# A change to a kernel

A Trainium2 kernel in raw Bass. Each change is traced through the code before it is run; then its result is given, and at the end why.

## The inputs

The reference program's inputs, by name, type and shape:

~~~text
x: float32 [100000, 64]
src: int32 [25000]
dst: int32 [25000]
edge_attr_64: float32 [25000, 64]
L0_gnn_gate_w: float32 [128, 1]
L0_gnn_gate_b: float32 [1]
L1_gnn_W1: float32 [64, 128]
L1_gnn_as1: float32 [2, 64]
L1_gnn_ad1: float32 [2, 64]
L1_gnn_b1: float32 [128]
L1_gnn_W2: float32 [128, 128]
L1_gnn_as2: float32 [2, 64]
L1_gnn_ad2: float32 [2, 64]
L1_gnn_b2: float32 [64]
L2_gnn_beta: float32 [1]
L3_gnn_Wl: float32 [64, 64]
L3_gnn_bl: float32 [64]
L3_gnn_Wn: float32 [64, 64]
L3_gnn_bn: float32 [64]
~~~

## The kernel

This version passes the check below. Parts that the changes do not touch are left out, as marked.

~~~python
from contextlib import ExitStack
import concourse.bass as bass
from concourse import mybir
F32 = mybir.dt.float32
I32 = mybir.dt.int32
BF16 = mybir.dt.bfloat16
ALU = mybir.AluOpType
ACT = mybir.ActivationFunctionType
AX = mybir.AxisListType.X
NODES, EDGES, D, H = 100000, 25000, 64, 2
P = 125
NJ = NODES // P
ROWS = EDGES + NODES
J = EDGES // P
NC = 8
# ... lines 16 to 18 left out
U = 2
# ... lines 20 to 22 left out
W1ROW, W2ROW = D + 5, 2 * D + 4
NW = W2ROW + 4 + D
# ... lines 25 to 34 left out
    def link(self, ins):
        self.n += 1
        ins.then_inc(self.sem, 1)
        self.eng.wait_ge(self.sem, self.base + self.n)
def pairs(eng, chunks, body, chain=None):
    before = chain.n if chain else 0
# ... lines 41 to 66 left out
    before = chain.n if chain else 0
# ... lines 68 to 76 left out
    if chain:
        chain.base, chain.n = 0, total + (pairs_n - 3) * per
    body(pairs_n, False, True, True)
    body(pairs_n + 1, False, False, True)
def build(nc, x, src, dst, edge_attr, gate_w, gate_b, W1, as1, ad1, b1, W2, as2, ad2, b2, beta, Wl, bl, Wn, bn, out):
    ctx = ExitStack()
    with ctx:
        def sb(name, shape, dt=F32):
            return ctx.enter_context(nc.sbuf_tensor(name, shape, dt))
        def sem(name):
            return ctx.enter_context(nc.semaphore(name))
        def sems(names):
            return [sem(n) for n in names.split()]
        ident = sb("ident", [128, 128])
        eps = sb("eps", [128, 1])
        eps8 = sb("eps8", [128, 1])
        w1_dup = sb("w1_dup", [128, 128])
        w1_t = sb("w1_t", [128, D])
        w1_t_diag = sb("w1_t_diag", [128, 128])
        w2_ext = sb("w2_ext", [128, 132])
# ... lines 97 to 112 stand in the diff
        att_tmp = sb("att_tmp", [128, 4, D])
        wn_diag = sb("wn_diag", [128, 128])
        wl_diag = sb("wl_diag", [128, 128])
# ... lines 116 to 122 stand in the diff
        bn_row = sb("bn_row", [1, D])
        bn_all = sb("bn_all", [P, D])
        bl_row = sb("bl_row", [1, D])
        gw = sb("gw", [P, 2, D])
        gb = sb("gb", [P, 1])
        beta_all = sb("beta_all", [P, 1])
        banks = ctx.enter_context(nc.psum_tensor("banks", [128, 8, 512], F32))
        bank = [banks[:, i, :] for i in range(8)]
        s_v, s_g = sems("s_v s_g")
        v = Chain(nc.vector, s_v)
        pool = Chain(nc.gpsimd, s_g)
        X1 = nc.dram_tensor("x1_rows", [ROWS, W1ROW], F32).ap()
        H2 = nc.dram_tensor("h2_rows", [ROWS, W2ROW], F32).ap()
        X2 = nc.dram_tensor("x2_rows", [ROWS, D], F32).ap()
        X3 = nc.dram_tensor("x3_rows", [ROWS, D], F32).ap()
        NORM = nc.dram_tensor("norm_rows", [NODES, 2], F32).ap()
        PLACES = nc.dram_tensor("edge_places", [2, EDGES], I32).ap()
        ED = nc.dram_tensor("x1_mixed_edge_rows", [EDGES, 2 * D], F32).ap()
        EP = nc.dram_tensor("edge_projections", [EDGES, D], F32).ap()
        SORTED = nc.dram_tensor("sorted_pairs", [2, SORT], I32).ap()
        def plane(name, dt=F32):
            return sb(name, [P, J], dt)
        def plane_all(name, dt=F32):
            t = sb(name, [PALL, J], dt)
            return t[0:PALL, :], t[0:P, :]
        A = sb("edge_rows", [PALL, J * (W1ROW + D)])
        def rows_of(at, width, parts=P):
            return A[0:parts, at:at + J * width].rearrange("p (j w) -> p j w", w=width)
        src_i_all, src_i = plane_all("src_i", I32)
        dst_i_all, dst_i = plane_all("dst_i", I32)
        scat_i_all, scat_i = plane_all("scat_i", I32)
        src_scat_i_all, src_scat_i = plane_all("src_scat_i", I32)
        key_i_all, key_i = plane_all("key_i", I32)
        dst_place_i_all, dst_place_i = plane_all("dst_place_i", I32)
        norm_d = plane("norm_d")
        norm_s_all, norm_s = plane_all("norm_s")
        src_place_i_all, src_place_i = norm_s_all.bitcast(I32), norm_s.bitcast(I32)
        col_i_all, col_i = src_i_all, src_i
        xs_all, xd_all = rows_of(0, D, PALL), rows_of(J * D, D, PALL)
        xs, xd = rows_of(0, D), rows_of(J * D, D)
        own4 = sb("own4", [P, J, 4])
# ... lines 164 to 170 stand in the diff
        def gather(g, to, table, idx, done, cols=range(J)):
            for j in cols:
                g.indirect_dma_start(out=to[:, j, :], out_offset=None, in_=table,
                                     in_offset=bass.IndirectOffsetOnAxis(ap=idx[:, j:j + 1], axis=0)).then_inc(done, 16)
        dens_selfs = sb("dens_selfs", [P, 4 * J])
        dens = [dens_selfs[:, h * J:h * J + J] for h in range(2)]
        selfs = [dens_selfs[:, (2 + h) * J:(3 + h) * J] for h in range(2)]
        bounds = {}
        def last_row(g, rows):
            if rows not in bounds:
                bounds[rows] = g.to_reg(rows - 1)
            return bounds[rows]
        def scatter(g, table, frm, idx, cols, done):
            for j in range(cols):
                g.indirect_dma_start(out=table, out_offset=bass.IndirectOffsetOnAxis(ap=idx[:, j:j + 1], axis=0),
                                     in_=frm[:, j, :] if len(frm.shape) == 3 else frm[:, j:j + 1], in_offset=None,
                                     bounds_check=last_row(g, table.shape[0]), oob_is_err=False).then_inc(done, 16)
        ALL = 16 * J
        s_ends, s_gx = sems("s_ends s_gx")
        s_made, s_const, s_w, s_wd, s_w1sb, s_mixp, s_pads = sems("s_made s_const s_w s_wd s_w1sb s_mixp s_pads")
        loads = [
            (w1_dup[0:D, :], W1), (w1_dup[D:128, :], W1),
            (w2_ext[:, 0:128], W2), (out_w[0:D, :], Wn),
            (att1[:, 0:2, :], as1.unsqueeze(0).to_broadcast([128, H, D])),
            (att1[:, 2:4, :], ad1.unsqueeze(0).to_broadcast([128, H, D])),
            (att2[:, 0:2, :], as2.unsqueeze(0).to_broadcast([128, H, D])),
            (att2[:, 2:4, :], ad2.unsqueeze(0).to_broadcast([128, H, D])),
            (b1_col[:, :], b1.unsqueeze(1)), (b2_row[:, :], b2.unsqueeze(0)), (bn_row[:, :], bn.unsqueeze(0)),
            (bn_all[:, :], bn.unsqueeze(0).to_broadcast([P, D])),
            (bl_row[:, :], bl.unsqueeze(0)),
            (gw[:, :, :], gate_w.rearrange("(s f) o -> o s f", s=2).to_broadcast([P, 2, D])),
            (gb[:, :], gate_b.unsqueeze(0).to_broadcast([P, 1])),
            (beta_all[:, :], beta.unsqueeze(0).to_broadcast([P, 1])),
        ]
        with nc.Block() as block:
            @block.sync
            def _(sp):
                sp.wait_ge(s_pads, 1)
                sp.dma_start(src_i[:, :], edges_of(src)).then_inc(s_ends, 16)
                sp.dma_start(dst_i[:, :], edges_of(dst)).then_inc(s_ends, 16)
                for to, frm in loads:
                    sp.dma_start(to, frm).then_inc(s_w, 16)
                sp.wait_ge(s_made, 1)
                for h in range(2):
                    half = slice(h * D, h * D + D)
# ... lines 216 to 230 stand in the diff
                pool.link(g.affine_select(out=ident[:, :], in_=ident[:, :], compare_op=ALU.not_equal, fill=1.0,
                                          base=0, pattern=[[-1, 128]], channel_multiplier=1))
                g.memset(eps[:, :], EPS)
                g.memset(eps8[:, :], 1e-8).then_inc(s_const, 1)
                g.wait_ge(s_ends, 2 * 16)
                gather(g, xs_all, x, src_i_all, s_gx, range(START[0]))
            @block.vector
            def _(dve):
                for t in (src_i_all, dst_i_all, key_i_all, src_place_i_all):
                    done = dve.memset(t, 0)
                done.then_inc(s_pads, 1)
                for t in (scat_i_all, src_scat_i_all):
# ... lines 243 to 249 stand in the diff
                def centre(rows, m):
                    v.link(dve.tensor_reduce(row_mean[0:rows, :], m, AX, ALU.add))
                    v.link(dve.tensor_scalar(row_mean[0:rows, :], row_mean[0:rows, :], 1.0 / D, None, ALU.mult))
                    v.link(dve.tensor_scalar(m, m, row_mean[0:rows, :], None, ALU.subtract))
                for k in range(4):
                    part = slice((k % H) * D, (k % H) * D + D)
                    v.link(dve.tensor_tensor(att_tmp[:, k, :], w1_dup[:, part], att1[:, k, :], ALU.mult))
                v.link(dve.tensor_reduce(wa[:, :], att_tmp[:, :, :], AX, ALU.add))
                for h in range(2):
                    half = slice(h * D, h * D + D)
                    dve.tensor_copy(wa_pair[half, 4 * h:4 * h + 4], wa[half, :])
                for k in range(4):
                    part = slice((k % H) * D, (k % H) * D + D)
                    v.link(dve.tensor_tensor(att_tmp[:, k, :], w2_ext[:, part], att2[:, k, :], ALU.mult))
                v.link(dve.tensor_reduce(w2_ext[:, 128:132], att_tmp[:, :, :], AX, ALU.add))
                for h in range(H):
                    centre(128, w2_ext[:, h * D:h * D + D])
                v.link(dve.tensor_tensor(w2_mean[:, :], w2_ext[:, 0:D], w2_ext[:, D:128], ALU.add))
                v.link(dve.tensor_scalar(w2_mean[:, :], w2_mean[:, :], 0.5, None, ALU.mult))
                dve.wait_ge(s_mixp, 1)
                v.link(dve.tensor_copy(w1_t[:, :], bank[0][:, 0:D]))
                for h in range(H):
                    half = slice(h * D, h * D + D)
                    done = dve.tensor_copy(w1_t_diag[half, half], w1_t[half, :])
                done.then_inc(s_w1sb, 1)
                dve.wait_ge(s_mixp, 2)
                y_cols = slice(W2ROW + 4, NW)
                v.link(dve.tensor_copy(heads_w[:, :], bank[3][:, 0:W2ROW]))
                v.link(dve.tensor_copy(node_w[0:D, 0:W2ROW], bank[1][0:D, 0:W2ROW]))
                v.link(dve.tensor_copy(node_w[0:D, W2ROW:W2ROW + 4], wa[0:D, :]))
                v.link(dve.tensor_tensor(node_w[0:D, y_cols], bank[1][0:D, W2ROW:W2ROW + D], ident[0:D, 0:D], ALU.add))
                centre(D, node_w[0:D, y_cols])
                v.link(dve.tensor_tensor(out_w[0:D, :], out_w[0:D, :], ident[0:D, 0:D], ALU.add))
                centre(D, out_w[0:D, :])
                v.link(dve.memset(bias_row[:, :], 0.0))
                v.link(dve.tensor_copy(bias_row[:, 0:W2ROW], bank[2][0:1, 0:W2ROW]))
                centre(1, b2_row[:, :])
                for cols in (slice(0, D), slice(D, 2 * D)):
                    v.link(dve.tensor_tensor(bias_row[:, cols], bias_row[:, cols], b2_row[:, :], ALU.add))
                v.link(dve.tensor_tensor(bias_row[:, y_cols], bank[2][0:1, W2ROW:W2ROW + D], b2_row[:, :], ALU.add))
# ... lines 290 to 303 stand in the diff
            def _(pe):
                pe.wait_ge(s_w, 16 * len(loads))
                pe.wait_ge(s_const, 1)
                pe.transpose(bank[0][:, 0:D], w1_dup[0:D, :], ident[0:D, 0:D]).then_inc(s_mixp, 1)
                pe.wait_ge(s_w1sb, 1)
                pe.matmul(bank[3][:, 0:W2ROW], w1_t_diag[:, :], w2_ext[:, :], start=True, stop=True)
                for rows, w in ((bank[1][0:D, :], w1_t[:, :]), (bank[2][0:1, :], b1_col[:, :])):
                    pe.matmul(rows[:, 0:W2ROW], w, w2_ext[:, :], start=True, stop=True)
                    done = pe.matmul(rows[:, W2ROW:W2ROW + D], w, w2_mean[:, :], start=True, stop=True)
                done.then_inc(s_mixp, 1)
        def rowbuf(name, width, n=U):
            return [sb(f"{name}{u}", [P, NC, width]) for u in range(n)]
        def rowbuf_all(name, width):
            pair = [sb(f"{name}{u}", [PALL, NC, width]) for u in range(U)]
            return pair, [t[0:P] for t in pair]
        n_in, n_c, n_sq = rowbuf("n_in", D), rowbuf("n_c", D), rowbuf("n_sq", D)
        n_out_all, n_out = rowbuf_all("n_out", D)
        r_h2 = rowbuf("r_h2", W2ROW)
        r_x2_all, r_x2 = rowbuf_all("r_x2", D)
        r_x3, r_x3_all = r_x2, r_x2_all
        n_t = [sb(f"n_t{u}", [128, NC // 2 * P]) for u in range(U)]
# ... lines 325 to 327 left out
        e_dup = [sb(f"e_dup{u}", [P, NC, 2, D]) for u in range(U)]
        NCH = NJ // NC
        def phase(name, names, double=""):
            made = {n: sem(f"s_{name}_{n}") for n in names.split()}
            made.update({n: [sem(f"s_{name}_{n}{u}") for u in range(U)] for n in double.split()})
            return type(name, (), made)
        def flat(t):
            return t.rearrange("p c f -> p (c f)")
        def wide(t, width=D):
            return t.unsqueeze(2).to_broadcast([P, t.shape[1], width])
        def cols3(t):
            return t.rearrange("p (c f) -> p c f", f=D)
        def is_first(i):
            return isinstance(i, int) and i == 0
        def is_at(i, n):
            return isinstance(i, int) and i == n
        def h2_slot(c):
            return bank[4 + c // 3][0:P, c % 3 * W2ROW:c % 3 * W2ROW + W2ROW]
        def rows_dma(sp, to, frm, done):
            for part in (slice(0, SPLIT), slice(SPLIT, P)):
                sp.dma_start(to[part, :], frm[part, :]).then_inc(done, 16)
# ... lines 349 to 366 stand in the diff
            def store(i):
                for u in range(U):
                    sp.wait_ge(sn.terms, 4 * i + 2 * u + 2)
                    rows_dma(sp, node_rows(X1[EDGES:ROWS], i, u, W1ROW), flat(r_x1[u][:, :, :]), sn.x1_out[u])
                    sp.wait_ge(sn.row, 4 * i + 2 * u + 2)
                    rows_dma(sp, node_rows(H2[EDGES:ROWS], i, u, W2ROW), flat(r_h2[u][:, :, :]), sn.h2_out[u])
            def store_x2(i):
                for u in range(U):
                    sp.wait_ge(sn.x2, 2 * i + u + 1)
                    rows_dma(sp, node_rows(X2[EDGES:ROWS], i, u, D), flat(r_x2[u][:, :, :]), sn.x2_out[u])
            def load_next(i):
                for u in range(U):
                    sp.wait_ge(sn.centred, 2 * i + u + 1)
                    load(i + 1, u)
            for u in range(U):
                load(0, u)
            load_next(0)
            load_next(1)
            with nc.sync.Fori(2, NPAIRS - 1) as i:
                store(i - 2)
                load_next(i)
# ... lines 388 to 394 left out
        def nodes_dve(dve):
            def body(i, a, b, c):
# ... lines 397 to 401 left out
                if c:
                    for u in range(U):
                        if not is_at(i, 2):
                            dve.wait_ge(sn.x1_out[u], ROWS_DONE * k)
                        dve.tensor_copy(r_x1[u][:, :, 0:D], x1_in[u][:, :, 0:D]).then_inc(sn.x1_rows, 1)
                if b:
                    for u in range(U):
# ... lines 409 to 413 left out
                        dve.tensor_tensor(x1_in[u][:, :, 0:D], n_c[u][:, :, :], wide(n_r[u][:, :]), ALU.mult).then_inc(sn.x1, 1)
# ... lines 415 to 432 left out
        def nodes_act(act):
            def body(i, a, b, c):
# ... lines 435 to 439 left out
                for u in range(U):
                    if c:
                        act.wait_ge(sn.x1_rows, 2 * k + u + 1)
                        for h in range(2):
                            act.wait_ge(sn.product, 4 * k + 2 * u + h + 1)
                            y = product[h][:, :, :, W2ROW + 4:NW]
                            nc.scalar.copy(half(r_x1[u][:, :, D + 1:W1ROW], h), product[h][:, :, :, W2ROW:W2ROW + 4]).then_inc(sn.terms, 1)
# ... lines 447 to 450 left out
                            nc.scalar.copy(half(e_dup[u][:, :, 0, :], h), y)
                            nc.scalar.copy(half(r_h2[u][:, :, :], h), product[h][:, :, :, 0:W2ROW]).then_inc(sn.row, 1)
                    if b:
                        act.wait_ge(sn.turned, 2 * j + u + 1)
                        transposed_act(u).then_inc(sn.turned_sb, 1)
                if a:
                    for u in range(U):
                        act.wait_ge(sn.centred, 2 * i + u + 1)
                        nc.scalar.activation(flat(n_sq[u][:, :, :]), flat(n_c[u][:, :, :]), ACT.Square, scale=D ** -0.5).then_inc(sn.squares, 1)
                if c:
                    for u in range(U):
                        act.wait_ge(sn.var2, 2 * k + u + 1)
                        nc.scalar.activation(n_sd2[u][:, :], n_var2[u][:, :], ACT.Sqrt, bias=eps[0:P, :]).then_inc(sn.dev2, 1)
            skewed3(nc.scalar, NPAIRS, body)
        def nodes_pe(pe):
            def body(i, a, b, c):
                j, k = i - 1, i - 2
                for u in range(U):
                    if c:
                        pe.wait_ge(sn.turned_sb, 2 * k + u + 1)
# ... lines 471 to 479 stand in the diff
                        transposed_rows(pe, x1_in[u], u).then_inc(sn.turned, 1)
            skewed3(nc.tensor, NPAIRS, body)
        assert ROWS // P // NC % 2
        sx3 = phase("x3", "squares var dev x3", "loaded stored")
        X3CH = ROWS // P // NC
        def x3_sp(sp):
            def load(i, u):
                rows_dma(sp, flat(r_x2[u][:, :, :]), node_rows(X2, i, u, D), sx3.loaded[u])
            def store(i, u):
                rows_dma(sp, node_rows(X3, i, u, D), flat(n_out[u][:, :, :]), sx3.stored[u])
            for u in range(U):
                load(0, u)
            with nc.sync.Fori(1, X3CH // 2) as i:
                for u in range(U):
                    sp.wait_ge(sx3.x3, 2 * i - 1 + u)
                    load(i, u)
                    store(i - 1, u)
            for u in range(U):
                sp.wait_ge(sx3.x3, X3CH - 2 + u)
                if u < X3CH % 2:
# ... lines 500 to 518 left out
        def x3_act(act):
            def body(i, us):
                for u in us:
                    act.wait_ge(sx3.loaded[u], ROWS_DONE * i + ROWS_DONE)
                    nc.scalar.activation(flat(n_sq[u][:, :, :]), flat(r_x2[u][:, :, :]), ACT.Square, scale=D ** -0.5).then_inc(sx3.squares, 1)
# ... lines 524 to 531 left out
        def out_load(sp, i, q):
            for u in range(U):
                if not is_first(i) and not is_at(i, 1):
                    sp.wait_ge(so.turned, 2 * i - 3 + u)
                rows_dma(sp, flat(o_in[q][u][:, :, :]), node_rows(X3[EDGES:ROWS], i, u, D), so_loaded[q][u])
        def out_store(sp, i, q):
            for u in range(U):
                sp.wait_ge(so.row, 2 * i + u + 1)
                rows_dma(sp, node_rows(out, i, u, D), flat(o_out[q][u][:, :, :]), so_stored[q][u])
# ... lines 541 to 551 left out
        def out_pe(pe):
            def body(i, q, a, b):
                if b:
                    for u in range(U):
# ... lines 556 to 559 left out
                        for c in range(NC // 2):
                            done = pe.matmul(y_bank(1 - q, u)[:, c * 128:(c + 1) * 128], n_t[u][:, c * P:(c + 1) * P], wn_pair[:, :],
                                             start=False, stop=c == NC // 2 - 1)
                        done.then_inc(so.y, 1)
                if a:
                    for u in range(U):
                        pe.wait_ge(so_loaded[q][u], ROWS_DONE // 2 * (i - q) + ROWS_DONE)
                        for c in range(NC // 2):
                            done = pe.transpose(bank[5 + u][:, c * P:(c + 1) * P], flat(o_in[q][u][:, 2 * c:2 * c + 2, :]), ident[0:P, 0:P])
                        done.then_inc(so.turned, 1)
            skewed_by_two(nc.tensor, NPAIRS, body)
        def out_act(act):
            def body(i, q, a, b):
                if b:
                    for u in range(U):
                        act.wait_ge(so.y, 2 * i - 1 + u)
                        nc.scalar.activation(flat(n_sq[u][:, :, :]), y_bank(1 - q, u), ACT.Square, scale=D ** -0.5).then_inc(so.squares, 1)
                        if not is_at(i, 1) and not is_at(i, 2):
                            act.wait_ge(so.row, 2 * i - 5 + u)
                        nc.scalar.copy(e_dup[u][:, :, 1 - q, :], cols3(y_bank(1 - q, u))).then_inc(so.copied, 1)
                if a:
                    for u in range(U):
                        act.wait_ge(so.turned, 2 * i + u + 1)
                        nc.scalar.copy(n_t[u][:, :], bank[5 + u][:, 0:NC // 2 * P]).then_inc(so.turned_sb, 1)
# ... lines 584 to 588 left out
        def out_dve(dve, start, end):
            def body(k, q, first):
                at = 4 * k + 2 * q + 1
                for u in range(U):
                    dve.wait_ge(so.squares, at + u)
                    dve.tensor_reduce(n_var[u][:, :], n_sq[u][:, :, :], AX, ALU.add).then_inc(so.var, 1)
                for u in range(U):
                    dve.wait_ge(so.dev, at + u)
# ... lines 597 to 599 left out
                    dve.wait_ge(so.copied, at + u)
# ... lines 601 to 632 left out
        def tall(row):
            return row[:, :].unsqueeze(1).to_broadcast([P, NC, D])
# ... lines 635 to 650 left out
        def transpose_pe(pe, frm, rows, cols):
            crossings["pe"] += 1
            pe.wait_ge(s_tin, crossings["pe"])
            pe.transpose(crossings["bank"][0:cols, 0:rows], frm, ident[0:rows, 0:rows]).then_inc(s_tout, 1)
        def segments_dve(dve):
# ... lines 656 to 662 left out
            transpose_dve(dve, dve.tensor_copy(cross_in[0:P, :], reach_f[:, J - 1:J].to_broadcast([P, 128])))
            v.link(dve.tensor_copy(pass_f_t[:, :], crossings["bank"][:, 0:P]))
            dve.tensor_scalar(pen_f_t[:, :], pass_f_t[:, :], 1.0, -LOW, ALU.subtract, ALU.mult)
            transpose_dve(dve, dve.tensor_copy(cross_in[0:P, :], reach_r[:, 0:1].to_broadcast([P, 128])))
            v.link(dve.tensor_copy(pass_r_t[:, :], crossings["bank"][:, 0:P]))
# ... lines 668 to 674 left out
                transpose_dve(dve, dve.tensor_tensor_scan(crossed[0:n, P - 1::-1], pass_r_t[0:n, ::-1], crossings["bank"][0:n, P - 1::-1], 0.0, ALU.mult, ALU.add))
# ... lines 676 to 681 left out
            v.link(dve.tensor_copy(to, crossings["bank"][0:P, 0:n]))
# ... lines 683 to 685 left out
        def over_segments(dve, kind, ws):
# ... lines 687 to 699 left out
            at, n = 0 if kind == "hold" else J - 1, len(ws)
            for k, w in enumerate(ws):
                done = dve.tensor_copy(ends[:, k:k + 1], w[:, at:at + 1])
            v.link(done)
            carry_dve(dve, ends[:, 0:n], n, kind, carry_in[:, 0:n])
            for k, w in enumerate(ws):
# ... lines 706 to 713 left out
        def scan_rows_dve(dve, rows, features):
            for f in features:
                done = dve.tensor_tensor_scan(rows[:, :, f], cont[:, :], rows[:, :, f], 0.0, ALU.mult, ALU.add)
            v.link(done)
        def sum_rows_dve(dve, rows, carry):
            for f in range(D):
                done = dve.tensor_tensor_scan(rows[:, :, f], cont[:, :], rows[:, :, f], 0.0, ALU.mult, ALU.add)
                if f % SCANS_BETWEEN == SCANS_BETWEEN - 1:
                    v.link(done)
            carry_dve(dve, rows[:, J - 1, :], D, "sum", carry[:, :])
# ... lines 724 to 726 left out
        def repeat_act(to, factors, done=None):
            ins = nc.scalar.copy(to[:, :, 1:SW], factors.unsqueeze(1).to_broadcast([P, FPS, NC]))
# ... lines 729 to 737 left out
        def add_carry(dve, to, rows, carry, i, u, tmp):
            v.link(dve.tensor_tensor(tmp, wide(chunk(reach_f, i, u)), tall(carry), ALU.mult))
            v.link(dve.tensor_tensor(to, chunk(rows, i, u), tmp, ALU.add))
# ... lines 741 to 763 left out
        def sort_sp(sp):
            sp.wait_ge(s_sfill, 1)
            for to, frm in ((ki_srt, PLACES[0]), (di_srt, PLACES[1])):
                sp.dma_start(to[0:FULL, :], frm[0:FULL * SF].rearrange("(p f) -> p f", f=SF)).then_inc(s_sorting, 16)
                sp.dma_start(to[FULL:FULL + 1, 0:EDGES - FULL * SF], frm[FULL * SF:EDGES].unsqueeze(0)).then_inc(s_sorting, 16)
        def sort_store_sp(sp):
            sp.wait_ge(s_sorted, 1)
            for n, frm in enumerate((ki_srt, di_srt)):
                sp.dma_start(SORTED[n].rearrange("(p f) -> p f", f=SF), frm[:, :]).then_inc(s_sorting, 16)
# ... lines 773 to 821 left out
        def sort_pe(pe, part):
            now = 0
            for what, _ in STEPS[part[0]:part[1]]:
                if what == "turn":
                    crossings["pe"] += 1
                    pe.wait_ge(s_tin, crossings["pe"])
                    for h in range(SF // 128):
                        part = slice(h * 128, h * 128 + 128)
                        ins = pe.transpose(bank[0][:, part], k_srt[now][:, part], ident[:, :])
# ... lines 831 to 835 left out
        def load_order(sp, keys, done):
            sp.dma_start(key_i[:, :], edges_of(keys)).then_inc(done, 16)
            sp.dma_start(prev_i[1:P, :], keys[J - 1:EDGES - 1].rearrange("(p j) -> p j", j=J)).then_inc(done, 16)
            sp.dma_start(prev_i[0:1, 1:J], keys[0:J - 1].unsqueeze(0)).then_inc(done, 16)
            sp.dma_start(next_i[0:P - 1, :], keys[1:EDGES - J + 1].rearrange("(p j) -> p j", j=J)).then_inc(done, 16)
            sp.dma_start(next_i[P - 1:P, 0:J - 1], keys[EDGES - J + 1:EDGES].unsqueeze(0)).then_inc(done, 16)
        def order_dve(dve):
            segments_dve(dve)
        def first_ends(dve, place, tmp, at):
            v.link(dve.tensor_tensor(first_end[:, :], reach_f[:, :], last[:, :], ALU.mult))
            v.link(dve.tensor_tensor(tmp, first_end[:, :], place, ALU.mult))
            dve.tensor_reduce(at[:, 0:1], tmp, AX, ALU.add)
            v.link(dve.tensor_reduce(at[:, 1:2], first_end[:, :], AX, ALU.add))
            dve.tensor_copy(first_i[:, :], at[:, 0:1])
            v.link(dve.tensor_scalar(at[:, 1:2], at[:, 1:2], 1.0, -float(FAR), ALU.subtract, ALU.mult))
            v.link(dve.tensor_tensor(at[:, 1:2], at[:, 0:1], at[:, 1:2], ALU.add))
            dve.tensor_copy(first_scat_i[:, :], at[:, 1:2])
# ... lines 853 to 904 left out
        def edge_rows(t, i, u, width):
            return t.rearrange("(p j) f -> p (j f)", p=P)[:, bass.ds((2 * i + u) * NC * width, NC * width)]
# ... lines 907 to 918 left out
        def deviation_act(act, s, i, us, r=0, rounds=1, frm=None):
            for u in us:
                if frm is None:
                    act.wait_ge(s.centred, s.done_turns + turn(i, 1, 0, u, us))
                nc.scalar.activation(flat(n_sq[u][:, :, :]), flat(n_c[u][:, :, :]) if frm is None else frm(u), ACT.Square,
# ... lines 924 to 927 left out
        def transpose_pairs(pe, frm, to):
            for c in range(NC // 2):
                done = pe.transpose(to[:, c * P:(c + 1) * P], flat(frm[:, 2 * c:2 * c + 2, :]), ident[0:P, 0:P])
            return done
        def product_pairs(pe, u, w, to, alone=True):
# ... lines 933 to 935 left out
        def scatter_pass(s, parts):
            def program(g):
                def body(i, us):
                    for rows_ready, table, rows, idx, done in parts:
                        for u in us:
                            g.wait_ge(rows_ready, turn(i, 1, 0, u, us))
                            scatter(g, table, rows[u], idx[:, (2 * i + u) * NC:(2 * i + u + 1) * NC], NC, done[u])
# ... lines 943 to 949 left out
        p_in, p_out = ([flat(t[:, :, :])[:, k * NC * D:(k + 1) * NC * D] for t in r_h2] for k in range(2))
        p_t = [both_x_t[:, u * (NC // 2 * P):(u + 1) * (NC // 2 * P)] for u in range(U)]
# ... lines 952 to 969 left out
        def project_pe(pe):
            def product(i):
# ... lines 972 to 976 left out
                for c in range(NC // 2):
                    done = pe.matmul(bank[6 + u][0:P, c * 128:(c + 1) * 128], p_t[u][:, c * P:(c + 1) * P], wl_diag[:, :], start=False, stop=c == NC // 2 - 1)
                done.then_inc(sp_.y, 1)
            for i in range(ECH):
# ... lines 981 to 984 left out
                for c in range(NC // 2):
                    done = pe.transpose(bank[4 + u][:, c * P:(c + 1) * P], p_in[u][:, c * 128:(c + 1) * 128], ident[0:P, 0:P])
                done.then_inc(sp_.turned, 1)
                if i:
                    product(i - 1)
            product(ECH - 1)
        def project_act(act):
            def row(i):
# ... lines 993 to 995 left out
                nc.scalar.copy(p_out[i % 2], bank[6 + i % 2][0:P, :]).then_inc(sp_.row, 1)
            for i in range(ECH):
                act.wait_ge(sp_.turned, i + 1)
                nc.scalar.copy(p_t[i % 2], bank[4 + i % 2][:, 0:NC // 2 * P]).then_inc(sp_.turned_sb, 1)
# ... lines 1000 to 1004 left out
        def gather_groups(g, to, table, idx):
            for n, (start, end) in enumerate(groups):
# ... lines 1007 to 1012 left out
        fetched = flat(r_x2[0][:, :, :])[:, 0:W1ROW]
        at = 2 * (NC // 2 * P)
        gate_sums = both_x_t[0:P, at:at + D * SW].rearrange("p (f c) -> p f c", c=SW)
        gate_cont = [both_x_t[0:P, at + D * SW + u * FPS * SW:at + D * SW + (u + 1) * FPS * SW].rearrange("p (f c) -> p f c", c=SW) for u in range(U)]
        crossings["bank"] = bank[7]
        with nc.Block() as block:
# ... lines 1019 to 1034 left out
            def _(sp):
                nodes_sp(sp)
                sp.wait_ge(s_places, 4)
                for n, places in enumerate((src_place_i, dst_place_i)):
# ... lines 1039 to 1042 left out
                for i in range(ECH):
                    sp.wait_ge(s0.row, i + 1)
                    rows_dma(sp, edge_rows(X1[0:EDGES], i // 2, i % 2, W1ROW), flat(r_x1[i % 2][:, :, :]), s0.stored[i % 2])
                projected(sp)
            @block.vector
            def _(dve):
# ... lines 1049 to 1057 left out
                def dots(rows, k, to, chunks):
                    for at in range(chunks[0], chunks[1], 2):
                        some = range(at, min(at + 2, chunks[1]))
                        for i in some:
                            done = dve.tensor_tensor(e_dup[i % 2][:, :, 1, :], rows[:, i * NC:i * NC + NC, :],
                                                     gw[:, k, :].unsqueeze(1).to_broadcast([P, NC, D]), ALU.mult)
# ... lines 1064 to 1067 left out
                def step(i):
                    if i < ECH:
                        c, t = slice(i * NC, i * NC + NC), ring[i % 4]
# ... lines 1071 to 1093 left out
                for n, (start, end) in enumerate(groups):
                    a, b = start * NC, end * NC
                    c = slice(a, b)
# ... lines 1097 to 1131 left out
            def _(act):
# ... lines 1133 to 1135 left out
                def step(i):
                    if i < ECH:
# ... lines 1138 to 1141 left out
                        nc.scalar.activation(flat(n_sq[i % 2][:, :, :]), flat(ring[i % 4][:, :, :]), ACT.Square, scale=D ** -0.5).then_inc(s0.squares, 1)
# ... lines 1143 to 1146 left out
                    if 2 <= i <= ECH + 1:
# ... lines 1148 to 1153 left out
                        nc.scalar.copy(r_x1[k % 2][:, :, 0:D], n_out[k % 2][:, :, :])
                        act.wait_ge(s0.turned, k + 1)
                        nc.scalar.copy(n_t[k % 2][:, :], bank[k % 2][:, 0:NC // 2 * P]).then_inc(s0.turned_sb, 1)
                    if i >= 3:
# ... lines 1158 to 1160 left out
                        nc.scalar.copy(own4[:, m * NC:m * NC + NC, :], terms)
                        nc.scalar.copy(r_x1[m % 2][:, :, D + 1:W1ROW], terms).then_inc(s0.row, 1)
                for n, (start, end) in enumerate(groups):
                    c = slice(start * NC, end * NC)
# ... lines 1165 to 1173 left out
                nc.scalar.copy(n_t[1][:, 0:P], bank[0][:, 0:P]).then_inc(s0.turned_sb, 1)
                act.wait_ge(s0.terms, ECH + 1)
                nc.scalar.copy(first_x1[:, D + 1:W1ROW], bank[2][0:P, 0:4]).then_inc(s0.row, 1)
            @block.tensor
            def _(pe):
                nodes_pe(pe)
                project_pe(pe)
                def products(i):
# ... lines 1182 to 1185 left out
                    for c in range(NC // 2):
                        done = pe.matmul(bank[2 + u][0:P, 8 * c:8 * c + 8], n_t[u][:, c * P:c * P + P], wa_pair[:, :], start=True, stop=True)
# ... lines 1188 to 1196 left out
                pe.transpose(bank[0][:, 0:P], flat(n_out[0][:, 0:2, :]), ident[0:P, 0:P]).then_inc(s0.turned, 1)
                pe.wait_ge(s0.turned_sb, ECH + 1)
                pe.wait_ge(s0.row, ECH)
                pe.matmul(bank[2][0:P, 0:8], n_t[1][:, 0:P], wa_pair[:, :], start=True, stop=True).then_inc(s0.terms, 1)
# ... lines 1201 to 1205 left out
        GPSIMD_COLS, VECTOR_COLS = slice(0, SHARE), slice(SHARE, J)
        s_shared = sem("s_shared")
        def weigh3(eng, chain, at):
            return eng.tensor_tensor(xc[:, at, :], xc[:, at, :], wide(heads[0][:, at]), ALU.mult)
# ... lines 1210 to 1214 left out
        all_sums = both_x_t[0:P, 0:H * D * SW].rearrange("p (h f c) -> p h f c", h=H, c=SW)
        sums = [all_sums[:, h] for h in range(H)]
        all_factors = both_x_t[0:P, H * D * SW:H * D * SW + U * H * FPS * SW].rearrange("p (k f c) -> p k f c", f=FPS, c=SW)
        factors = [[all_factors[:, H * u + h] for h in range(H)] for u in range(U)]
        LAST = NC * (groups[-1][1] - groups[-1][0])
        pass_scaled = w1_t_diag[:, 0:P]
# ... lines 1221 to 1235 left out
        def running_softmax(dve, s, rows, at, n):
            a, b = (NC * c for c in groups[n])
            c, w = slice(a, b), b - a
# ... lines 1239 to 1242 left out
            for h in range(H):
                done = dve.tensor_tensor(run[:, 2 + h, 0:w], rows[:, c, at + h], dens[h][:, c], ALU.add)
# ... lines 1245 to 1269 left out
        def merge_own(dve, s, n, share):
            a, b = (NC * c for c in groups[n])
            c, w = slice(a, b), b - a
# ... lines 1273 to 1291 left out
        def sum_chunk(dve, s, i, start, rows_of_head):
            c, w = slice(i * NC, i * NC + NC), slice((i - start) * NC, (i - start) * NC + NC)
# ... lines 1294 to 1300 left out
        def factors_act(act, s, i, start):
            if i >= 2:
                act.wait_ge(s.x, i - 1)
            w = slice((i - start) * NC, (i - start) * NC + NC)
# ... lines 1305 to 1319 left out
        def ends_in(dve, s):
# ... lines 1321 to 1330 left out
            for h in range(H):
                transpose_dve(dve, dve.tensor_copy(cross_in[0:P, 0:D + 1], end_exp[:, h:h + 1].to_broadcast([P, D + 1])))
                dve.tensor_copy(pass_scaled[0:D + 1, :], crossings["bank"][0:D + 1, 0:P])
# ... lines 1334 to 1336 left out
                transpose_dve(dve, dve.tensor_tensor_scan(crossed[0:D + 1, 1:P + 1], pass_scaled[0:D + 1, :], crossings["bank"][0:D + 1, 0:P], 0.0, ALU.mult, ALU.add))
                dve.tensor_copy(mass_in[:, h:h + 1], crossings["bank"][0:P, D:D + 1])
                v.link(dve.tensor_copy(carry_rows[h][:, :], crossings["bank"][0:P, 0:D]))
# ... lines 1340 to 1358 left out
        with nc.Block() as block:
# ... lines 1360 to 1374 left out
            def _(dve):
# ... lines 1376 to 1379 left out
                for n, (start, end) in enumerate(groups):
# ... lines 1381 to 1383 left out
                    for i in range(start, end):
                        u, w = i % 2, slice((i - start) * NC, (i - start) * NC + NC)
# ... lines 1386 to 1410 left out
            def _(pe):
                over_segments_pe(pe, "hold", 2)
                sort_pe(pe, PARTS[1])
                def turn_chunk(i):
# ... lines 1415 to 1418 left out
                    for c in range(NC):
                        done = pe.transpose(bank[2 * u + c // 4][:, c % 4 * P:(c % 4 + 1) * P], e_dup[u][:, c, :, :].rearrange("p h f -> p (h f)"), ident[0:P, 0:P])
                    done.then_inc(s1.turned, 1)
                def heads_chunk(i):
# ... lines 1423 to 1426 left out
                    for c in range(NC):
                        if c % 3 == 0:
                            cols = min(3, NC - c) * W2ROW
# ... lines 1430 to 1442 left out
                pe.transpose(bank[0][:, 0:P], first_mixed.rearrange("p h f -> p (h f)"), ident[0:P, 0:P]).then_inc(s1.turned, 1)
                pe.wait_ge(s1.turned_sb, ECH + 1)
                pe.wait_ge(s1.row, ECH)
                add_bias(pe, bank[4][0:P, 0:W2ROW], h2_bias[:, 0:W2ROW])
                pe.matmul(bank[4][0:P, 0:W2ROW], turned_pair[0][0][:, 0:P], heads_w[:, :], start=False, stop=True).then_inc(s1.h2, 1)
            @block.scalar
            def _(act):
                def own_chunk(i):
# ... lines 1451 to 1455 left out
                    for c in range(NC):
                        at = i * NC + c
                        for h in range(H):
                            done = nc.scalar.activation(e_dup[u][:, c, h, :], r_x1[u][:, c, 0:D], ACT.Copy, scale=tops[h][:, at:at + 1])
                    done.then_inc(s1.own, 1)
                def turned_chunk(i):
                    act.wait_ge(s1.turned, i + 1)
                    for b in range(2):
                        done = nc.scalar.copy(turned_pair[i % 2][b], bank[2 * (i % 2) + b][:, 0:NC // 2 * P])
                    done.then_inc(s1.turned_sb, 1)
                def row_chunk(i):
# ... lines 1467 to 1470 left out
                    for b, cols in enumerate((3, 3, 2)):
                        at = bank[4 + b][0:P, 0:cols * W2ROW]
                        nc.scalar.copy(own4[:, i * NC + 3 * b:i * NC + 3 * b + cols, :], at.rearrange("p (c w) -> p c w", w=W2ROW)[:, :, 2 * D:W2ROW])
                        done = nc.scalar.copy(flat(r_h2[u][:, 3 * b:3 * b + cols, :]), at)
                    done.then_inc(s1.row, 1)
                for n, (start, end) in enumerate(groups):
# ... lines 1477 to 1497 left out
                nc.scalar.copy(turned_pair[0][0][:, 0:P], bank[0][:, 0:P]).then_inc(s1.turned_sb, 1)
                act.wait_ge(s1.h2, ECH + 1)
                act.wait_ge(s1.stored[1], ROWS_DONE * (ECH // 2))
                nc.scalar.copy(first_row, bank[4][0:P, 0:W2ROW]).then_inc(s1.row, 1)
            @block.sync
            def _(sp):
                def load(i):
                    rows_dma(sp, flat(r_x1[i % 2][:, :, :]), edge_rows(X1[0:EDGES], i // 2, i % 2, W1ROW), s1.loaded[i % 2])
                for i in range(U):
                    load(i)
                def store_heads(i):
                    sp.wait_ge(s1.row, i + 1)
                    rows_dma(sp, edge_rows(H2[0:EDGES], i // 2, i % 2, W2ROW), flat(r_h2[i % 2][:, :, :]), s1.stored[i % 2])
                for i in range(ECH):
                    u = i % 2
                    sp.wait_ge(s1.x, i + 1)
                    rows_dma(sp, edge_rows(ED, i // 2, u, 2 * D), flat(e_dup[u][:, :, :, :].rearrange("p c h f -> p c (h f)")), s1.mixed[u])
# ... lines 1515 to 1522 left out
        ha = rows_of(0, W2ROW)
        fetched_parts, fetched_h2, fetched_x1 = flat(n_out[0][:, :, :])[:, 0:2 * D], r_h2[0][:, 0, :], r_x1[1][:, 0, :]
        first_own, first_y, first_x2 = small[:, 31:33], n_out[1][:, 0:4, :], r_x2[1][:, 0, :]
        with nc.Block() as block:
            @block.gpsimd
            def _(g):
                gather_groups(g, rows_of(0, W2ROW, PALL), H2, src_place_i_all)
# ... lines 1530 to 1542 left out
            def _(dve):
# ... lines 1544 to 1548 left out
                def step(i, start):
                    u = i % 2
                    if i < ECH:
                        w = slice((i - start) * NC, (i - start) * NC + NC)
# ... lines 1553 to 1570 left out
                for n, (start, end) in enumerate(groups):
# ... lines 1572 to 1598 left out
            def _(pe):
                over_segments_pe(pe, "hold", 2)
                sort_pe(pe, PARTS[2])
                for i in range(ECH):
# ... lines 1603 to 1608 left out
                    for k, term in enumerate(terms):
                        done = pe.matmul(cols3(bank[1 + i % 4][0:P, :]), ident[0:P, 0:P], term, start=k == 0, stop=k == len(terms) - 1)
# ... lines 1611 to 1613 left out
            def _(act):
                def own_chunk(i):
# ... lines 1616 to 1619 left out
                    for c in range(NC):
                        at = i * NC + c
                        for h, to in enumerate((n_in[u], n_c[u])):
                            done = nc.scalar.activation(to[:, c, :], r_h2[u][:, c, h * D:h * D + D], ACT.Copy, scale=tops[h][:, at:at + 1])
                    done.then_inc(s2.own, 1)
                def norm_chunk(i):
                    if i < ECH:
                        act.wait_ge(s2.y, i + 1)
                        nc.scalar.activation(flat(n_sq[i % 2][:, :, :]), bank[1 + i % 4][0:P, :], ACT.Square, scale=D ** -0.5).then_inc(s2.squares, 1)
# ... lines 1629 to 1631 left out
                for n, (start, end) in enumerate(groups):
# ... lines 1633 to 1650 left out
            def _(sp):
                def load(i):
                    u = i % 2
                    rows_dma(sp, flat(r_x1[u][:, :, :]), edge_rows(X1[0:EDGES], i // 2, u, W1ROW), s2.loaded[u])
                    rows_dma(sp, flat(r_h2[u][:, :, :]), edge_rows(H2[0:EDGES], i // 2, u, W2ROW), s2.loaded[u])
                def store(i):
                    sp.wait_ge(s2.row, i + 1)
                    rows_dma(sp, edge_rows(X2[0:EDGES], i // 2, i % 2, D), flat(r_x2[i % 2][:, :, :]), s2.stored[i % 2])
# ... lines 1659 to 1661 left out
                for i in range(ECH):
                    u = i % 2
                    sp.wait_ge(s2.x, i + 1)
                    rows_dma(sp, edge_rows(ED, i // 2, u, 2 * D), flat(e_dup[u][:, :, :, :].rearrange("p c h f -> p c (h f)")), s2.mixed[u])
# ... lines 1666 to 1678 left out
        with nc.Block() as block:
# ... lines 1680 to 1686 left out
            def _(g):
                g.wait_ge(s_ordered, ORDER_DONE[1])
                for n, (start, end) in enumerate(groups):
# ... lines 1690 to 1692 left out
                for n, (start, end) in enumerate(groups):
# ... lines 1694 to 1699 left out
            def _(dve):
# ... lines 1701 to 1706 left out
                for n, (start, end) in enumerate(groups):
# ... lines 1708 to 1762 left out
        def edges_dma(sp, to, table, n, done):
            rows = table[0:EDGES].rearrange("(p j) f -> p j f", p=P)
            cols = slice(groups[n][0] * NC, groups[n][1] * NC)
            for part in (slice(0, SPLIT), slice(SPLIT, P)):
                sp.dma_start(to[part, cols, :], rows[part, cols, :]).then_inc(done, 16)
        with nc.Block() as block:
            @block.sync
            def _(sp):
# ... lines 1771 to 1780 left out
                for n, (start, end) in enumerate(zip(starts, starts[1:])):
# ... lines 1782 to 1797 left out
            def _(dve):
# ... lines 1799 to 1802 left out
                def message(n):
                    cols = slice(groups[n][0] * NC, groups[n][1] * NC)
# ... lines 1805 to 1808 left out
                for n, (start, end) in enumerate(zip((0, *OUT_CUTS), OUT_CUTS)):
# ... lines 1810 to 1851 left out
            def _(act):
                out_act(act)
                def body(i, us):
                    for u in us:
                        act.wait_ge(s4.sum_turned, turn(i, 1, 0, u, us))
                        nc.scalar.copy(n_t[u][:, :], bank[4 + u][:, 0:NC // 2 * P]).then_inc(s4.sum_turned_sb, 1)
# ... lines 1858 to 1875 left out
~~~

## The check

Each version is built for the chip and then run in the instruction-level simulator with its race detector on. The run must end, and the outputs must be finite and agree with the reference within bounds. A version can fail by a data race, a semaphore race, a deadlock, NaN or inf, wrong values, a read of memory that it has not written, or a refusal by the build. The simulator fills memory that was never written with NaN and refuses most reads of bytes that still belong to an earlier tile.

## Change 1, to the kernel above

~~~diff
--- before.py
+++ after.py
@@ -97,16 +97,18 @@
         w2_mean = sb("w2_mean", [128, D])
         heads_w = sb("heads_w", [128, W2ROW])
         wa = sb("wa", [128, 4])
-        node_w = sb("node_w", [D + 1, NW])
+        node_w = sb("node_w", [128, NW])
         out_w = sb("out_w", [D, D])
         wn_pair = sb("wn_pair", [128, 128])
         wn_bias = sb("wn_bias", [3, NC * D], BF16)
         wl_bias = sb("wl_bias", [3, NC * D], BF16)
         h2_bias = sb("h2_bias", [3, 3 * W2ROW], BF16)
         ones3 = sb("ones3", [3, 128], BF16)
-        bias_parts = [sb(f"bias_parts{n}", [1, 3, w], BF16) for n, w in enumerate((D, D, W2ROW))]
-        piece = sb("bias_part", [1, W2ROW], BF16)
-        rest = sb("bias_rest", [1, W2ROW])
+        bias_parts = [sb(f"bias_parts{n}", [1, 3, w], BF16) for n, w in enumerate((D, D, NW))]
+        node_bias = sb("node_bias", [128, 2 * NW], BF16)
+        ones_pair = sb("ones_pair", [128, P], BF16)
+        piece = sb("bias_part", [1, NW], BF16)
+        rest = sb("bias_rest", [1, NW])
         wa_pair = sb("wa_pair", [128, 8])
         att1 = sb("att1", [128, 4, D])
         att2 = sb("att2", [128, 4, D])
@@ -116,7 +118,7 @@
         bias_row = sb("bias_row", [1, NW])
         r_x1 = [sb(f"r_x1{u}", [P, NC, W1ROW]) for u in range(U)]
         both_x_t = sb("x_t", [128, U * NC * P])
-        x_t = [both_x_t[0:D + 1, u * NC * P:(u + 1) * NC * P] for u in range(U)]
+        x_t = [both_x_t[:, u * NC // 2 * P:(u + 1) * NC // 2 * P] for u in range(U)]
         row_mean = sb("row_mean", [128, 1])
         b1_col = sb("b1_col", [128, 1])
         b2_row = sb("b2_row", [1, D])
@@ -164,7 +166,7 @@
         fill = A[0:P, J * D:J * D + 2 * NJ].rearrange("p (j a) -> p j a", a=2)
         norm_place_all = A[:, 2 * J * D + NC * (D + 1):2 * J * D + NC * (D + 1) + 2 * J].rearrange("p (j a) -> p j a", a=2)
         norm_place = norm_place_all[0:P, :, :]
-        x1_in = [t[:, 0:NC * (D + 1)].rearrange("p (c f) -> p c f", f=D + 1)
+        x1_in = [t[:, 0:NC * D].rearrange("p (c f) -> p c f", f=D)
                  for t in (own4[:, :, :].rearrange("p j a -> p (j a)"), A[0:P, 2 * J * D:])]
         def edges_of(t):
             return t.rearrange("(p j) -> p j", p=P)
@@ -216,15 +218,19 @@
                     sp.dma_start(wl_diag[half, half], Wl).then_inc(s_wd, 16)
                     sp.dma_start(wn_diag[half, half], Wn).then_inc(s_wd, 16)
                 sp.wait_ge(s_made, 2)
-                sp.dma_start(node_w[D:D + 1, :], bias_row[:, :]).then_inc(s_wd, 16)
+                sp.dma_start(node_w[D:2 * D, :], node_w[0:D, :]).then_inc(s_wd, 16)
+                for h in range(2):
+                    for k in range(3):
+                        sp.dma_start(node_bias[h * D + k:h * D + k + 1, :].rearrange("o (c f) -> o c f", f=NW),
+                                     bias_parts[2][:, k].unsqueeze(1).to_broadcast([1, 2, NW])).then_inc(s_wd, 16)
                 for h in range(2):
                     half = slice(h * D, h * D + D)
                     sp.dma_start(wn_pair[half, half], out_w[:, :]).then_inc(s_wd, 16)
                 for to, frm, times, width in ((wn_bias, bias_parts[0], NC, D), (wl_bias, bias_parts[1], NC, D), (h2_bias, bias_parts[2], 3, W2ROW)):
                     for k in range(3):
                         sp.dma_start(to[k:k + 1, :].rearrange("o (c f) -> o c f", f=width),
-                                     frm[:, k].unsqueeze(1).to_broadcast([1, times, width])).then_inc(s_wd, 16)
-                sp.wait_ge(s_wd, (4 + 1 + 2 + 9) * 16)
+                                     frm[:, k, 0:width].unsqueeze(1).to_broadcast([1, times, width])).then_inc(s_wd, 16)
+                sp.wait_ge(s_wd, (4 + 1 + 6 + 2 + 9) * 16)
             @block.gpsimd
             def _(g):
                 pool.link(g.memset(ident[:, :], 0.0))
@@ -243,7 +249,10 @@
                     dve.memset(t, FAR)
                 dve.memset(norm_place_all, 0.0)
                 dve.memset(dst_place_i_all, 0)
-                for t in (w1_t_diag, wl_diag, wa_pair, wn_pair):
+                dve.memset(ones_pair[:, :], 0.0)
+                for h in range(2):
+                    v.link(dve.memset(ones_pair[h * D:h * D + 3, :], 1.0))
+                for t in (node_bias, w1_t_diag, wl_diag, wa_pair, wn_pair):
                     dve.memset(t[:, :], 0.0)
                 dve.memset(wn_diag[:, :], 0.0).then_inc(s_made, 1)
                 dve.wait_ge(s_w, 16 * len(loads))
@@ -290,14 +299,13 @@
                 centre(1, bias_row[:, y_cols])
                 centre(1, bn_row[:, :])
                 v.link(dve.memset(ones3[:, :], 1.0))
-                for row, to, w in ((bn_row, bias_parts[0], D), (bl_row, bias_parts[1], D), (bias_row, bias_parts[2], W2ROW)):
+                for row, to, w in ((bn_row, bias_parts[0], D), (bl_row, bias_parts[1], D), (bias_row, bias_parts[2], NW)):
                     v.link(dve.tensor_copy(rest[:, 0:w], row[:, 0:w]))
                     for k in range(3):
                         v.link(dve.tensor_copy(piece[:, 0:w], rest[:, 0:w]))
                         v.link(dve.tensor_copy(to[:, k], piece[:, 0:w]))
                         v.link(dve.tensor_tensor(rest[:, 0:w], rest[:, 0:w], piece[:, 0:w], ALU.subtract))
                 for u in range(U):
-                    dve.memset(x1_in[u][:, :, D:D + 1], 1.0)
                     done = dve.memset(r_x1[u][:, :, D:D + 1], 1.0)
                 done.then_inc(s_made, 1)
             @block.tensor
@@ -349,18 +357,18 @@
         def node_rows(t, i, u, width):
             return t.rearrange("(p j) f -> p (j f)", p=P)[:, bass.ds((2 * i + u) * NC * width, NC * width)]
         def transposed_rows(pe, rows, u):
-            for c in range(NC):
-                done = pe.transpose(bank[4 + 2 * u + c // 4][0:D + 1, c % 4 * P:c % 4 * P + P], rows[:, c, :], ident[0:P, 0:P])
+            for c in range(NC // 2):
+                done = pe.transpose(bank[4 + u][:, c * P:(c + 1) * P], flat(rows[:, 2 * c:2 * c + 2, :]), ident[0:P, 0:P])
             return done
         def transposed_act(u):
-            return nc.scalar.copy(x_t[u][:, :].rearrange("f (b n) -> f b n", b=2), banks[0:D + 1, 4 + 2 * u:6 + 2 * u, 0:NC // 2 * P])
+            return nc.scalar.copy(x_t[u], bank[4 + u][:, 0:NC // 2 * P])
         def add_bias(pe, to, bias):
             pe.matmul(to, ones3[:, 0:P], bias, start=True, stop=False)
         sn = phase("node", "centred squares squares2 var var2 dev dev2 x1 turned turned_sb x1_rows product terms row x2", "loaded x1_out h2_out x2_out")
         product = [banks[0:P, 2 * h:2 * h + 2, 0:2 * NW].rearrange("p b (c w) -> p b c w", w=NW) for h in range(2)]
         NPAIRS = NCH // 2
         def half(t, h):
-            return t[:, h * NC // 2:(h + 1) * NC // 2, :].rearrange("p (b c) w -> p b c w", c=2)
+            return t[:, h * NC // 2:(h + 1) * NC // 2, :].rearrange("p (c b) w -> p b c w", b=2)
         def nodes_sp(sp):
             def load(i, u):
                 rows_dma(sp, flat(n_in[u][:, :, :]), node_rows(x, i, u, D), sn.loaded[u])
@@ -471,9 +479,13 @@
                         for h in range(2):
                             if u or not is_at(i, 2):
                                 pe.wait_ge(sn.row, 4 * k - 1 + 2 * u + h)
-                            for n in range(NC // 2):
-                                at = (h * NC // 2 + n) * P
-                                done = pe.matmul(product[h][:, n // 2, n % 2, :], x_t[u][:, at:at + P], node_w[:, :], start=True, stop=True)
+                            for b in range(2):
+                                pe.matmul(bank[2 * h + b][0:P, 0:2 * NW], ones_pair[b * D:b * D + D, :], node_bias[b * D:b * D + D, :], start=True, stop=False)
+                            for n in range(2):
+                                at = (2 * h + n) * P
+                                for b in range(2):
+                                    rows = slice(b * D, b * D + D)
+                                    done = pe.matmul(product[h][:, b, n, :], x_t[u][rows, at:at + P], node_w[rows, :], start=False, stop=n == 1)
                             done.then_inc(sn.product, 1)
                     if b:
                         pe.wait_ge(sn.x1, 2 * j + u + 1)
~~~

### Trace

1. The diff in order.
 - `node_w` goes from [65, 200] to [128, 200]. `bias_parts[2]`, `piece` and `rest` widen from 132 to 200. New bf16 tensors: `node_bias` [128, 400] and `ones_pair` [128, 125].
 - `x_t[u]` becomes 128 partitions by 500 columns of `both_x_t`.
 - `x1_in` rows narrow from 65 to 64.
 - Sync: the bias row DMA is replaced by a copy of `node_w`, plus six `node_bias` DMAs; the final `s_wd` wait changes.
 - Vector: new memsets, two with links; the loop width for `bias_row` becomes NW; the memset of column D in `x1_in` goes.
 - `transposed_rows`, `transposed_act` and `half` change: banks 4 and 5 only, with pairs interleaved.
 - `nodes_pe`: bias matmuls plus K=64 matmuls into banks 0 to 3.

2. Space. Added bytes per partition: `node_bias` 800, `ones_pair` 250, `bias_parts[2]` 3·68·2 = 408, `piece` 136, `rest` 272. That is 1866 before padding. Partition growth of `node_w` costs nothing, since an allocation reserves its bytes on all partitions. The full total cannot be formed from the printed lines; growth is small.

3. Slices. `u * NC // 2 * P` evaluates as (u·8)//2·125, so u=0 gives 0:500 and u=1 gives 500:1000. `x1_in[0]` uses 512 of the 800 columns of `own4`. `x1_in[1]` ends at 2·J·D+512, below `norm_place_all` at +520. No overlap.

4. Does `s_wd` reach the wait? Four diagonal DMAs, one `node_w`, six `node_bias`, two `wn_pair` and nine bias rows make 22. The wait is (4+1+6+2+9)·16 = 352 = 22·16. It is met only when all have landed.

5. Who writes the sources of those DMAs? `node_w[0:D, :]` is filled by linked copies into columns 0:132, 132:136 and 136:200, the last centred with links. That covers all 200 columns. `bias_row` is memset whole, then 0:132 and 136:200 are written, leaving zeros at 132:136. The loop with w=NW splits all 200 columns into three pieces, each step linked. The second `s_made` increment follows them, and sync waits for 2. `node_w[D:2 * D]` receives 64 rows from 64 disjoint rows. Each `node_bias` row is viewed [1, 2, 200] and the source is broadcast to [1, 2, 200]. The shapes match.

6. `node_bias` is zeroed by the Vector engine before `s_made` reaches 1, and its DMAs come after 2. Rows 0 to 2 and 64 to 66 hold the pieces; the other rows are finite zeros. `h2_bias` now takes `frm[:, k, 0:width]`, with width 132. For the other two the slice is the whole width of 64.

7. `ones_pair`: `dve.memset(ones_pair[:, :], 0.0)` carries no link, and `v.link(dve.memset(ones_pair[h * D:h * D + 3, :], 1.0))` overwrites rows 0 to 2 and 64 to 66. Is that write after write unordered? Both are on the Vector queue. The VectorE page of the Trainium skill describes strict FIFO with a pipe flush between operations, and its measured hazard is a read after a write. Here nothing is read: a memset has no input, so no stale value can be picked up, and the later write lands later. The code is less careful than at `bias_row`, where the memset is linked before the overwrite. Whether the detector asks for a wait between two in-order writes is not settled by the printed lines, so a residual risk remains. The two added links raise `v.n` and the semaphore together; `pairs` takes `before = chain.n`, so that offset is relative.

8. Transposes. Input `flat(rows[:, 2c:2c+2, :])` is [125, 128], output is [128, 125] at column c·125, ending at 500 of 512. `bank[4 + u]` is rewritten at trip i only after `pe.wait_ge(sn.turned_sb, 2 * k + u + 1)`. For i=2, u=0, k=0 that waits for 1, the ACT copy of pair 0. The last trips wait the same way. Chunk 2c lies on partitions 0 to 63 and chunk 2c+1 on 64 to 127.

9. Products. For h=1, n=1, b=0: at = 3·125, partitions 0 to 63, which is chunk 6; the result goes to `product[1][:, 0, 1, :]`. `half(t, 1)` starts at chunk 4, and "(c b)" with c=1, b=0 gives 4+2 = 6. For h=0, n=0, b=1: chunk 1, and `half` gives 1. The mapping agrees for every printed user of `half`. The remaining users stand on omitted lines.

10. Bias. `ones_pair[b * D:b * D + D, :]` is [64, 125] and `node_bias` is [64, 400], both starting at partition 0 or 64. The output is 400 columns of bank 2h+b, with start=True. The sum over three one-rows gives the bias twice across the columns, once per n. The next two matmuls use start=False on columns 0:200 and 200:400, so they add where the bits are set. No second start clears the bank. Mixing a bf16 bias with fp32 products in one group is also what `add_bias` does.

11. Row tiles. The PSUM page warns that two TensorE writes from different row tiles into one bank collide. Do they meet here? Bank 2h+0 is written only with b=0, rows 0 to 63, and bank 2h+1 only with b=1, rows 64 to 127. Bias and product in each bank share a row tile. The concurrent tiles always name different banks.

12. The only increment is on the last matmul (b=1, n=1). The TensorE page says matmuls complete in program order even across tiles, so b=0 has also finished when `sn.product` rises. The `sn.row` wait, 4k−1+2u+h, still stands before the bias matmul; for k=0, u=1, h=0 it is 1, the copy out of banks 0 and 1.

13. `x_t[u]` is overwritten by ACT only after it waited for `sn.product` of both halves for that u. Later `p_t[u]` occupies the same 500 columns; its writer runs on ACT after those waits. `gate_sums` starts at column 1000, now outside `x_t`.

14. Was the removed ones column read elsewhere? The printed reader `dve.tensor_copy(r_x1[u][:, :, 0:D], x1_in[u][:, :, 0:D])` takes 64 columns. `r_x1` column D keeps its own memset. The writer of `x1_in` fills all 64 columns before `sn.x1`. No unwritten byte enters a transpose.

15. Weighing. Layout, banks, counts and values agree. The one soft spot is the unlinked zero memset of step 7, possible as a race but in order on one queue. The riskiest new access is the pair of row-tiled matmul streams, closed by `bank[2 * h + b]`, one bank per row tile. The forecast is a pass, with a data race as the alternative.

Verdict before the run: it passes the check (chance of passing: 66 in 100).

### Result

The version failed with a data race.

~~~text
RaceCondition: Single-core race (core 0)
WRITE(ones_pair) without proper synchronization with prior op WRITE(ones_pair) which is DVE instruction #9, but this WRITE is only synchronized with DVE instructions through #0.
Prior Instruction I-177 : DVE Memset out=[dt.bfloat16@ones_pair_set:[[125, 128], [1, 125]]] mode=Const constant=0 
Current Instruction I-178 : DVE Memset out=[dt.bfloat16@ones_pair_set:[[125, 3], [1, 125]]] mode=Const constant=16256  update:S[s_v]++1
~~~

## Trying a fix

Step 7 found it. I-177 is the unlinked zero memset of `ones_pair`, DVE instruction #9; I-178 is the linked memset of its first 3 rows, synchronized only through #0. Queue order does not satisfy the detector, so the zero memset needs its own `v.link`.

~~~diff
--- before.py
+++ after.py
@@ -250,5 +250,5 @@
                 dve.memset(norm_place_all, 0.0)
                 dve.memset(dst_place_i_all, 0)
-                dve.memset(ones_pair[:, :], 0.0)
+                v.link(dve.memset(ones_pair[:, :], 0.0))
                 for h in range(2):
                     v.link(dve.memset(ones_pair[h * D:h * D + 3, :], 1.0))
~~~

The link makes the Vector engine wait for the zero memset before either three-row memset, so both overwrites are ordered. The wait adds one to `v.n` and `s_v` alike and no memory. `node_bias` is zeroed well before its DMAs, behind `s_made`. The risk left is a fault that this early stop hid, in the row-tiled products, the bias group or an omitted user of the changed layout. Chance of passing: 83 in 100.

The patched version deadlocked.

~~~text
DeadlockException: Deadlock detected!
simulate(): machine quiescent with 17 timeline(s) still parked — deadlock:
  The program has branches, so an instruction said to be still to come may never run.
  Core 0: PE is stuck at I-5098 (Matmult, kernel.py:361): s_node_x1 (Sem118) is 100 and must be >= 101. Everything found on this core that adds to it has run; DVE I-3137 (TensorTensor, kernel.py:422) is the last in program order.
  Core 0: DVE is stuck at I-3161 (TensorReduce, kernel.py:432): s_node_squares2 (Sem113) is 198 and must be >= 200
~~~

### A second try, on top of the first

The first race is gone and was rightly named; the run now reaches a second fault that it hid. In `nodes_pe`, `body(i, a, b, c)` takes `b` as the flag of the transpose stage, but the change adds `for b in range(2)` loops, which leave `b` at 1. The flag is false with `c` true only in the closing `body(pairs_n + 1, False, False, True)`. `NPAIRS` is 50, so there i=51 and j=50. After the products of u=0, `if b:` holds and PE waits for 2·50+0+1 = 101 on `sn.x1`, which 50 pairs raise only to 100. The products of u=1 never issue, so the DVE wait likely starves for the last two squares: 198 of 200. The loop variable needs its own name; the trace missed this.

~~~diff
--- before.py
+++ after.py
@@ -480,11 +480,11 @@
                             if u or not is_at(i, 2):
                                 pe.wait_ge(sn.row, 4 * k - 1 + 2 * u + h)
-                            for b in range(2):
-                                pe.matmul(bank[2 * h + b][0:P, 0:2 * NW], ones_pair[b * D:b * D + D, :], node_bias[b * D:b * D + D, :], start=True, stop=False)
+                            for side in range(2):
+                                pe.matmul(bank[2 * h + side][0:P, 0:2 * NW], ones_pair[side * D:side * D + D, :], node_bias[side * D:side * D + D, :], start=True, stop=False)
                             for n in range(2):
                                 at = (2 * h + n) * P
-                                for b in range(2):
-                                    rows = slice(b * D, b * D + D)
-                                    done = pe.matmul(product[h][:, b, n, :], x_t[u][rows, at:at + P], node_w[rows, :], start=False, stop=n == 1)
+                                for side in range(2):
+                                    rows = slice(side * D, side * D + D)
+                                    done = pe.matmul(product[h][:, side, n, :], x_t[u][rows, at:at + P], node_w[rows, :], start=False, stop=n == 1)
                             done.then_inc(sn.product, 1)
                     if b:
~~~

With `side` as the loop name, `b` stays False in the closing call, PE skips the transposes and issues the products of u=1, and ACT and DVE get their last counts. Banks, operands and increments are unchanged. The node loop has already run to its last pair with no race reported. What remains open is the numeric comparison and the reuse of banks 4 and 5 and `both_x_t` by later phases, both of which the trace finds sound. Chance of passing: 88 in 100.

The patched version passed the check.

The run confirms both repairs under the simulator; the patched version was not run on a chip. The link supplies the missing order at the price of one more Vector wait, and the rename stops the stray transposes without giving up any of the change. That `b` is false with `c` true "only" in the closing call rests partly on left-out lines. The last forecast says of later uses of banks 4 and 5 and `both_x_t`: "both of which the trace finds sound". Step 8 covers those banks only within the node loop.

## Why change 1 failed

Two rules decide the case. A DVE write over bytes that an earlier DVE write covers needs that earlier write's completion to be synchronized; this comes from the detector's message, and program order on the queue does not count. Before the change there was no `ones_pair`.

`link` attaches its increment to the instruction it wraps and waits afterwards. Around the overwrite alone, it therefore orders what follows and not the zero memset before it.

The second rule is Python's: a `for` target is a name of the whole function, so a loop inside `body` rebinds a parameter of the same name for every later test. Before the change the inner loop ran over `n`, and `b` kept its flag.

Chip harm from the unlinked pair is unclear. The Trainium skill's VectorE page describes a flush between operations but calls it no visibility fence, and says that an instruction that is not held starts earlier. Its measured cases are stale reads after writes.

The trace in hindsight. Step 7 found the exact pair, then let it go on "the later write lands later". It credited the VectorE page with a strict FIFO. That wording stands on the TensorE and PSUM pages; the VectorE page speaks of a DRAIN and warns that it is no data-visibility fence.

The step also called the checker's demand unsettled. The printed code links the first write in the same pattern: `v.link(dve.memset(bias_row[:, :], 0.0))` stands directly before the overwrite by `tensor_copy`. Step 7 noticed the contrast and read it as mere carelessness.

The trace never compared the new loop variables with the parameters of `body`. Step 8 says "The last trips wait the same way" without asking whether a closing call adds transposes, and step 15's claim that the counts agree is false for the last call. The second run bore this out as a deadlock that the race had hidden.

Step 15 ranked the unlinked memset a soft spot and still forecast a pass. Other numbers hold on a recount: 1866 bytes, 22 DMAs against 352, `x1_in[1]` ending at +512 against +520.

To carry over. When a change fills a tensor and then overwrites part of it on the same Vector queue, check that the first write, or a later compute instruction on that queue ahead of the second write, carries the link or increment and that the wait for it stands before the second, or that an explicit drain stands between the two. The unlinked memset of `wa_pair` is covered in this way by the links on `att_tmp` and `wa` that stand before the copies into `wa_pair`; between the first two writes of `ones_pair` there was no instruction at all. A link on the second write does not order the pair. When a change adds a loop inside a function, also check that its variable is not a parameter or other local name whose earlier value later lines still read.
